# A change to a kernel

A Trainium2 kernel in raw Bass. Each change is traced through the code before it is run; then its result is given, and at the end why.

## The inputs

From the reference program:

~~~python
kernel_name = 'mk_decoder_postln_d1_seqx_r8_eb86b8'
~~~

The reference program's inputs, by name, type and shape:

~~~text
x: float32 [8, 128, 512]
ctx_4096: float32 [8, 128, 512]
mask_1x1xSxS2_ff0: float32 [1, 1, 128, 128]
L0_attn_w_in: float32 [1284, 512]
L0_attn_conv_w: float32 [768, 4]
L0_attn_conv_b: float32 [768]
L0_attn_A_log: float32 [4]
L0_attn_D: float32 [4]
L0_attn_dt_bias: float32 [4]
L0_attn_w_out: float32 [512, 512]
L0_attn_ln1_w: float32 [512]
L0_attn_ln2_w: float32 [512]
L0_attn_gate_w: float32 [1792, 512]
L0_attn_up_w: float32 [1792, 512]
L0_attn_down_w: float32 [512, 1792]
L0_xattn_Wq: float32 [4096, 512]
L0_xattn_Wk: float32 [1024, 512]
L0_xattn_Wv: float32 [1024, 512]
L0_xattn_Wo: float32 [512, 4096]
L0_xattn_q_norm_w: float32 [128]
L0_xattn_k_norm_w: float32 [128]
L0_ffn_router_w: float32 [4, 512]
L0_ffn_A: float32 [4, 16, 512]
L0_ffn_B: float32 [4, 512, 16]
~~~

## The kernel

This version passes the check below. Parts that the changes do not touch are left out, as marked.

~~~python
from contextlib import ExitStack
import concourse.bass as bass
from concourse import mybir
B, L, DM = 8, 128, 512
P = 128
KT = DM // P
HALF = 4
NTOK = HALF * L
NH, DSTATE, DCONV = 4, 128, 4
NCONV = 6
NPIECE = NCONV + NH
INTER = 1792
MLP_IT = INTER // (2 * P)
GROUPS, GH, HD = 8, 4, 128
NE, RANK = 4, 16
EPS = 1e-5
LORA_SCALE = 4.0
ATANH_TERMS = 8
def build_program(nc, x, ctx_t, mask, consts, chan, rows, w_dt, w_in, w_out, w_gu, w_dn,
                  w_q, w_kv, w_o, w_ra, w_b, out):
    fp32 = mybir.dt.float32
    f32r = mybir.dt.float32r
    bf16 = mybir.dt.bfloat16
    ALU = mybir.AluOpType
    ACT = mybir.ActivationFunctionType
    X = mybir.AxisListType.X
    ctx = ExitStack()
    with ctx:
        def sb(where, name, shape, dt=fp32):
            return where.enter_context(nc.sbuf_tensor(name, shape, dt))
        def sem(name):
            return ctx.enter_context(nc.semaphore(name))
        def f32(ap):
            return ap.bitcast(fp32)
# ... lines 35 to 37 left out
        w_hi = sb(ctx, "w_hi", [P, 5120], f32r)
        w_lo = sb(ctx, "w_lo", [P, 5120], f32r)
# ... lines 40 to 53 left out
        with ExitStack() as m:
# ... lines 55 to 58 left out
            cw = sb(m, "cw", [P, NCONV * DCONV + NCONV])
            a2 = sb(m, "a2", [P, NH])
            d2 = sb(m, "d2", [P, NH])
            dt_sb = sb(m, "dt_sb", [P, B * NH])
            sp = sb(m, "sp", [P, 7, HALF * NH])
            pre = sb(m, "pre", [P, 2, HALF, L + DCONV - 1])
            cbuf = sb(m, "cbuf", [P, 3, NTOK])
            th = sb(m, "th", [P, 3, NTOK])
            xbc = sb(m, "xbc", [P, 2, NCONV, NTOK])
            dt_row = sb(m, "dt_row", [NH, NTOK])
            diag_d = sb(m, "diag_d", [P, NH, L])
            zt = sb(m, "zt", [P, NH, B * L])
            xtok = sb(m, "xtok", [P, 2, P])
# ... lines 72 to 119 left out
        bank = [ctx.enter_context(nc.psum_tensor(f"bank{i}", [P, 512], fp32)) for i in range(8)]
# ... lines 121 to 146 left out
        setup_v, setup_a, setup_p = sem("setup_v"), sem("setup_a"), sem("setup_p")
        in_mm, conv_ev, conv_c, conv_th, conv_out = (sem("in_mm"), sem("conv_ev"), sem("conv_c"),
                                                     sem("conv_th"), sem("conv_out"))
        z_th, z_out = sem("z_th"), sem("z_out")
        dt_mm, dt_ev, dt_t = sem("dt_mm"), sem("dt_ev"), sem("dt_t")
        dt_a, dt_exp_done, dt_done, diag_done = sem("dt_a"), sem("dt_exp_done"), sem("dt_done"), sem("diag_done")
# ... lines 153 to 158 left out
        vch = sem("vch")
# ... lines 160 to 175 left out
        OUT_COL = 0
        DN_COL, GU_COL = 2048, 3072
        WKV_COL = 0
        WQ_COL = [1024, 1536, 3072, 3584]
        OUT_BANK = [6, 6, 6, 6, 6, 7, 6, 7]
        WQ_SLOT = [1, 3, 4, 5]
        WO_COL = [2048, 2560, 4096, 4608]
        RAC = NE + NE * RANK
        def kv_bank(g, n, j):
            return bank[2 + j % 2] if isinstance(g, int) and g == n == 0 else bank[2]
        def mamba_raw(p):
            return raw_b[:, (p - 4) * 512:(p - 3) * 512] if 4 <= p < 8 else raw_a[:, p % 8 * 512:(p % 8 + 1) * 512]
        @block.sync
        def _(sp_eng):
            def load_x(b):
                sp_eng.dma_start(res[:, b, :], x[b]).then_inc(ld_x[b], 16)
# ... lines 192 to 278 left out
        def _(pe):
            mm = nc.tensor.matmul
            def mm3(o, l_hi, l_lo, r_hi, r_lo, first, last):
                mm(o, l_hi, r_hi, start=first, stop=False)
                mm(o, l_hi, r_lo, start=False, stop=False)
                return mm(o, l_lo, r_hi, start=False, stop=last)
            def norm_t(i, banks):
                pe.wait_ge(n_x, i + 1)
                if i >= 2:
                    pe.wait_ge(n_lo, i - 1)
                for k in range(KT):
                    t = nc.tensor.transpose(banks[i % 2][:, k * P:(k + 1) * P],
                                            xn[:, i % 2, k * P:(k + 1) * P], ident)
                t.then_inc(n_t, 1)
            order = [(n, p) for n in range(2) for p in range(NPIECE)]
            def in_step(f):
                n, p = order[f]
                pe.wait_ge(win_l, p + 1)
                pe.wait_ge(n_lo, 4 * n + 4)
                if f >= 2:
                    pn, pp = order[f - 2]
                    if pp < NCONV:
                        pe.wait_ge(conv_ev, NCONV * pn + pp + 1)
                    else:
                        pe.wait_ge(z_out, NH * pn + pp - NCONV + 1)
                for k in range(KT):
                    c0 = p * 512 + k * P
                    tok = slice(n * NTOK, (n + 1) * NTOK)
                    t = mm3(bank[f % 2][:, :], w_hi[:, c0:c0 + P], w_lo[:, c0:c0 + P],
                            act_hi[:, k, tok], act_lo[:, k, tok], k == 0, k == KT - 1)
                t.then_inc(in_mm, 1)
            def dt_step(n):
                pe.wait_ge(dt_w, 2)
                pe.wait_ge(n_lo, 4 * n + 4)
                if n:
                    pe.wait_ge(dt_a, 1)
                for k in range(KT):
                    t = mm3(bank[6][0:NH, :], wdt_hi[:, k * NH:(k + 1) * NH], wdt_lo[:, k * NH:(k + 1) * NH],
                            act_hi[:, k, n * NTOK:(n + 1) * NTOK], act_lo[:, k, n * NTOK:(n + 1) * NTOK],
                            k == 0, k == KT - 1)
                t.then_inc(dt_mm, 1)
            def dt_turn(n):
                pe.wait_ge(dt_ev, n + 1)
                for j in range(HALF):
                    t = nc.tensor.transpose(bank[6][:, j * NH:(j + 1) * NH], dt_row[:, j * L:(j + 1) * L],
                                            ident[0:NH, 0:NH])
                t.then_inc(dt_t, 1)
            def ssm1(b):
                n, tok = b // HALF, slice(b % HALF * L, (b % HALF + 1) * L)
                pe.wait_ge(conv_out, NCONV * n + NCONV)
                if b:
                    pe.wait_ge(xt_ev, b)
                nc.tensor.transpose(bank[7][:, 0:P], xbc[:, n, 0, tok], ident).then_inc(xt_mm, 1)
                pe.wait_ge(md_done, b + 1)
                if b:
                    pe.wait_ge(exp_done, b)
                mm(bank[2][:, :], strict, md[:, b % 2, :, :], start=True, stop=True).then_inc(cum_mm, 1)
                if b >= 2:
                    pe.wait_ge(att_done, b - 1)
                mm(bank[3 + b % 2][:, :], xbc[:, n, 1, tok], xbc[:, n, 2:6, tok], start=True, stop=True).then_inc(sc_mm, 1)
            def ssm2(b):
                pe.wait_ge(att_done, b + 1)
                pe.wait_ge(xt_ev, b + 1)
                if b:
                    pe.wait_ge(y1_done, b)
                mm(bank[5][:, :], xtok[:, b % 2, :], att[:, :, :], start=True, stop=True).then_inc(y_mm, 1)
            def out_step(b):
                pe.wait_ge(wout_l, 4)
                pe.wait_ge(ylo_done, b + 1)
                if b == 5:
                    pe.wait_ge(xt_ev, 8)
                elif b:
                    pe.wait_ge(o_add, b if b < 6 else b - 1)
                for k in range(NH):
                    c0 = OUT_COL + k * 512
                    t = mm3(bank[OUT_BANK[b]][:, :], y_hi[:, b % 4, k, :], y_lo[:, b % 4, k, :],
                            w_hi[:, c0:c0 + 512], w_lo[:, c0:c0 + 512], k == 0, k == NH - 1)
                t.then_inc(o_mm, 1)
# ... lines 357 to 359 left out
            tb = (bank[0], bank[1])
            in_step(0)
            dt_step(0)
            in_step(1)
            dt_turn(0)
            for f in range(2, 6):
                in_step(f)
            for i in range(4, 8):
                norm_t(i, (bank[2], bank[3]))
                in_step(i + 2)
            dt_step(1)
            in_step(10)
            dt_turn(1)
            ssm1(0)
            in_step(11)
            ssm1(1)
            in_step(12)
            ssm2(0)
            ssm1(2)
            in_step(13)
            ssm2(1)
            ssm1(3)
            in_step(14)
            ssm2(2)
            in_step(15)
            ssm2(3)
            in_step(16)
            in_step(17)
            ssm1(4)
            in_step(18)
            ssm1(5)
            in_step(19)
            ssm2(4)
            pe.wait_ge(dt_a, 2)
            out_step(0)
            ssm1(6)
            ssm2(5)
            out_step(1)
            ssm1(7)
            ssm2(6)
            out_step(2)
            ssm2(7)
            out_step(3)
            pe.wait_ge(z_out, 8)
            for i in range(8, 12):
                norm_t(i, tb)
                out_step(i - 4)
            norm_t(12, tb)
            pe.wait_ge(y1_done, 8)
            def gu_step(c, k, n, turn=None):
                m_i = 2 * n + k
                pe.wait_ge(gu_l, 4 * c + 2 * k + 2)
# ... lines 412 to 659 left out
        def _(act):
            A = nc.scalar.activation
            def square(i):
                if i < 8:
                    act.wait_ge(ld_x[i], 16)
                else:
                    act.wait_ge(o_add, i - 7)
                if i >= 1:
                    act.wait_ge(n_ssq, i)
                A(junk[:, :], res[:, i % 8, :], ACT.Square, accum_out=stat[:, i:i + 1]).then_inc(n_ssq, 1)
            def norm_hi(i, banks):
                act.wait_ge(n_t, i + 1)
                b = i % 8
                A(act_hi[:, :, b * L:(b + 1) * L], banks[i % 2][:, :].rearrange("p (k n) -> p k n", k=KT),
                  ACT.Copy).then_inc(n_hi, 1)
            def win_hi(p):
                act.wait_ge(ld_win[p % 8], 16 * (p // 8 + 1))
                A(w_hi[:, p * 512:(p + 1) * 512], mamba_raw(p), ACT.Copy).then_inc(win_h, 1)
# ... lines 678 to 693 left out
            def in_evac(f):
                n, p = order[f]
                act.wait_ge(in_mm, f + 1)
                if p < NCONV:
                    q = NCONV * n + p
                    if q == 0:
                        act.wait_ge(setup_v, 4)
                    if q >= 2:
                        act.wait_ge(conv_c, q - 1)
                    A(pre[:, q % 2, :, DCONV - 1:], bank[f % 2][:, :].rearrange("p (s n) -> p s n", s=HALF),
                      ACT.Copy)
                    if q >= 3:
                        act.wait_ge(conv_out, q - 2)
                    A(cbuf[:, q % 3, :], bank[f % 2][:, :], ACT.Identity,
                      bias=cw[:, NCONV * DCONV + p:NCONV * DCONV + p + 1],
                      scale=cw[:, p * DCONV + DCONV - 1:p * DCONV + DCONV]).then_inc(conv_ev, 1)
                else:
                    i = NH * n + p - NCONV
                    if i >= 1:
                        act.wait_ge(z_out, i)
                    A(th[:, 0, :], bank[f % 2][:, :], ACT.Tanh, scale=0.5).then_inc(z_th, 1)
            def conv_tanh(q):
                act.wait_ge(conv_c, q + 1)
                if q >= 2:
                    act.wait_ge(conv_out, q - 1)
                A(th[:, 1 + q % 2, :], cbuf[:, q % 3, :], ACT.Tanh).then_inc(conv_th, 1)
            def dt_evac(n):
                act.wait_ge(dt_mm, n + 1)
                if n:
                    act.wait_ge(dt_t, n)
                A(dt_row[:, :], bank[6][0:NH, :], ACT.Copy).then_inc(dt_ev, 1)
            def dt_exp(n):
                act.wait_ge(dt_a, n + 1)
                A(sp[:, 2, :], sp[:, 1, :], ACT.Exp).then_inc(dt_exp_done, 1)
            def x_evac(b):
                act.wait_ge(xt_mm, b + 1)
                if b >= 2:
                    act.wait_ge(y_mm, b - 1)
                A(xtok[:, b % 2, :], bank[7][:, 0:P], ACT.Copy).then_inc(xt_ev, 1)
            def decay(b):
                act.wait_ge(cum_mm, b + 1)
                if b == 0:
                    act.wait_ge(setup_v, 4)
                if b >= 2:
                    act.wait_ge(att_done, b - 1)
                for h in range(NH):
                    t = A(em[:, b % 2, h, :], bank[2][:, h * L:(h + 1) * L], ACT.Exp, scale=a2[:, h:h + 1])
                t.then_inc(exp_done, 1)
            def y_split(b):
                act.wait_ge(y1_done, b + 1)
                if b >= 4:
                    act.wait_ge(o_mm, b - 3)
                A(y_hi[:, b % 4, :, :], yb[:, b % 2, :, :], ACT.Copy).then_inc(yhi_done, 1)
            in_evac(0)
            win_hi(4)
            dt_evac(0)
            in_evac(1)
            conv_tanh(0)
            win_hi(5)
            square(4)
            in_evac(2)
            conv_tanh(1)
            win_hi(6)
            dt_exp(0)
            square(5)
            in_evac(3)
            conv_tanh(2)
            win_hi(7)
            square(6)
            in_evac(4)
            conv_tanh(3)
            win_hi(8)
            square(7)
            in_evac(5)
            conv_tanh(4)
            norm_hi(4, nb)
            win_hi(9)
            in_evac(6)
            conv_tanh(5)
            norm_hi(5, nb)
            in_evac(7)
            norm_hi(6, nb)
            in_evac(8)
            norm_hi(7, nb)
            in_evac(9)
            dt_evac(1)
            in_evac(10)
            x_evac(0)
            decay(0)
            conv_tanh(6)
            in_evac(11)
            x_evac(1)
            decay(1)
            dt_exp(1)
            conv_tanh(7)
            in_evac(12)
            x_evac(2)
            decay(2)
            conv_tanh(8)
            y_split(0)
            in_evac(13)
            x_evac(3)
            decay(3)
            conv_tanh(9)
            y_split(1)
            in_evac(14)
            conv_tanh(10)
            y_split(2)
            in_evac(15)
            def wout_hi(k):
                if k == 0:
                    act.wait_ge(ld_wout, 16)
                    act.wait_ge(in_mm, 14)
                A(w_hi[:, OUT_COL + k * 512:OUT_COL + (k + 1) * 512], raw_b[:, k * 512:(k + 1) * 512],
                  ACT.Copy).then_inc(wout_h, 1)
            wout_hi(0)
            wout_hi(1)
            conv_tanh(11)
            y_split(3)
            in_evac(16)
            wout_hi(2)
            wout_hi(3)
            in_evac(17)
            x_evac(4)
            decay(4)
            in_evac(18)
            x_evac(5)
            decay(5)
            in_evac(19)
            tb = (bank[0], bank[1])
            def gu_hi(c, i):
                act.wait_ge(ld_gu, 16 * c + 16)
                if isinstance(c, int) and c == 0:
                    act.wait_ge(in_mm, 20)
                else:
                    act.wait_ge(gu_mm, 4 * c)
                A(w_hi[:, GU_COL + i * 512:GU_COL + (i + 1) * 512], raw_a[:, i * 512:(i + 1) * 512],
                  ACT.Copy).then_inc(gu_h, 1)
            def dn_hi(c, i):
                act.wait_ge(ld_dn, 16 * c + 16)
                if not (isinstance(c, int) and c == 0):
                    act.wait_ge(o_mm, 8 + 8 * c)
                A(w_hi[:, DN_COL + i * 512:DN_COL + (i + 1) * 512], raw_b[:, i * 512:(i + 1) * 512],
                  ACT.Copy).then_inc(dn_h, 1)
            gu_hi(0, 0)
            y_split(4)
            square(8)
            x_evac(6)
            decay(6)
            gu_hi(0, 1)
            y_split(5)
            x_evac(7)
            decay(7)
            square(9)
            gu_hi(0, 2)
            y_split(6)
            square(10)
            y_split(7)
            gu_hi(0, 3)
            for i in range(8, 12):
                square(i + 3)
                norm_hi(i, tb)
            square(15)
            norm_hi(12, tb)
            def silu(c, m_i):
                act.wait_ge(gu_mm, 4 * c + m_i + 1)
                if not (isinstance(c, int) and 4 * c + m_i < 2):
                    act.wait_ge(h_done, 4 * c + m_i - 1)
                A(sg[:, m_i % 2, :], bank[(2, 4)[m_i % 2]][:, :], ACT.Silu).then_inc(silu_done, 1)
# ... lines 863 to 1077 left out
        def _(pool):
            TT = nc.gpsimd.tensor_tensor
            def lo(dst, src, hi, done):
                TT(dst, src, f32(hi), ALU.subtract).then_inc(done, 1)
            def rsqrt(i):
                pool.wait_ge(n_var, i + 1)
                TT(rstd[:, i:i + 1], var[:, i:i + 1], pow_m[:, 0:1], ALU.pow).then_inc(n_rstd, 1)
            def win_rest(p):
                pool.wait_ge(win_h, p + 1)
                s = slice(p * 512, (p + 1) * 512)
                lo(w_lo[:, s], mamba_raw(p), w_hi[:, s], win_l)
            pool.wait_ge(setup_v, 2)
            nq = NCONV * DCONV + NCONV
            for i in range(4):
                rsqrt(i)
                if i == 3:
                    win_rest(0)
            win_rest(1)
            pool.wait_ge(setup_v, 4)
            pool.wait_ge(ld_small[0], 16)
            TT(diag_d[:, :, :], d2[:, :].unsqueeze(2).to_broadcast([P, NH, L]),
               ident.unsqueeze(1).to_broadcast([P, NH, L]), ALU.mult).then_inc(diag_done, 1)
            TT(qk_w[:, :], chan_sb[:, nq:nq + 1], chan_sb[:, nq + 1:nq + 2], ALU.mult).then_inc(setup_p, 1)
            for p in range(2, 6):
                win_rest(p)
            def decay_in(b):
                pool.wait_ge(dt_done, b // HALF + 1)
                if b == 0:
                    pool.wait_ge(ld_small[6], 16)
                if b >= 2:
                    pool.wait_ge(em_done, b - 1)
                    pool.wait_ge(cum_mm, b - 1)
                TT(md[:, b % 2, :, :], dt_sb[:, b * NH:(b + 1) * NH].unsqueeze(2).to_broadcast([P, NH, L]),
                   tri_half.unsqueeze(1).to_broadcast([P, NH, L]), ALU.mult).then_inc(md_done, 1)
            def decay_out(b):
                pool.wait_ge(exp_done, b + 1)
                TT(em[:, b % 2, :, :], em[:, b % 2, :, :], md[:, b % 2, :, :], ALU.mult).then_inc(em_done, 1)
            def y_rest(b):
                pool.wait_ge(yhi_done, b + 1)
                lo(y_lo[:, b % 4, :, :], yb[:, b % 2, :, :], y_hi[:, b % 4, :, :], ylo_done)
            for i in range(4, 8):
                rsqrt(i)
                win_rest(i + 2)
            decay_in(0)
            decay_in(1)
            def wout_rest(k):
                pool.wait_ge(wout_h, k + 1)
                s = slice(OUT_COL + k * 512, OUT_COL + (k + 1) * 512)
                lo(w_lo[:, s], raw_b[:, k * 512:(k + 1) * 512], w_hi[:, s], wout_l)
# ... lines 1127 to 1129 left out
            decay_in(3)
            decay_out(2)
            y_rest(0)
            decay_out(3)
            y_rest(1)
            decay_in(4)
            y_rest(2)
            wout_rest(0)
            wout_rest(1)
            decay_in(5)
            y_rest(3)
            wout_rest(2)
            wout_rest(3)
            def gu_rest(c, i):
                pool.wait_ge(gu_h, 4 * c + i + 1)
                s = slice(GU_COL + i * 512, GU_COL + (i + 1) * 512)
                lo(w_lo[:, s], raw_a[:, i * 512:(i + 1) * 512], w_hi[:, s], gu_l)
# ... lines 1147 to 1149 left out
                lo(w_lo[:, s], raw_b[:, i * 512:(i + 1) * 512], w_hi[:, s], dn_l)
            decay_out(4)
            decay_in(6)
            decay_out(5)
            decay_in(7)
            gu_rest(0, 0)
            y_rest(4)
            decay_out(6)
            rsqrt(8)
            y_rest(5)
            decay_out(7)
            gu_rest(0, 1)
            rsqrt(9)
            gu_rest(0, 2)
            y_rest(6)
            rsqrt(10)
            y_rest(7)
            gu_rest(0, 3)
            for i in range(11, 16):
                rsqrt(i)
            def add_x(b):
                pool.wait_ge(ld_xre[b // HALF], 16)
                pool.wait_ge(n_x, 9 + b)
                TT(res[:, b, :], res[:, b, :], xre[:, b, :], ALU.add).then_inc(x_add, 1)
# ... lines 1174 to 1272 left out
        def _(dve):
            V = nc.vector
            TT, STT, TS = V.tensor_tensor, V.scalar_tensor_tensor, V.tensor_scalar
            count = [0]
            def link(ins):
                count[0] += 1
                ins.then_inc(vch, 1)
                dve.wait_ge(vch, count[0])
            def lo(dst, src, hi, done):
                TT(dst, src, f32(hi), ALU.subtract).then_inc(done, 1)
            def rms_var(i):
                dve.wait_ge(n_ssq, i + 1)
                TS(var[:, i:i + 1], stat[:, i:i + 1], 1.0 / DM, EPS, ALU.mult, ALU.add).then_inc(n_var, 1)
            def rms_x(i):
                dve.wait_ge(n_rstd, i + 1)
                if i == 0:
                    dve.wait_ge(ld_small[1], 16)
                if i >= 2:
                    dve.wait_ge(n_t, i - 1)
                STT(xn[:, i % 2, :], res[:, i % 8, :], rstd[:, i:i + 1],
                    row_sb[:, i // 8 * DM:(i // 8 + 1) * DM], ALU.mult, ALU.mult).then_inc(n_x, 1)
            def norm_lo(i, banks):
                dve.wait_ge(n_hi, i + 1)
                b = i % 8
                lo(act_lo[:, :, b * L:(b + 1) * L], banks[i % 2][:, :].rearrange("p (k n) -> p k n", k=KT),
                   act_hi[:, :, b * L:(b + 1) * L], n_lo)
            nb = (bank[2], bank[3])
            V.memset(pre[:, :, :, :], 0.0).then_inc(setup_v, 1)
            V.memset(pow_m[:, :], -0.5).then_inc(setup_v, 1)
            rms_var(0)
            rms_var(1)
# ... lines 1304 to 1319 left out
            dve.wait_ge(setup_a, 1)
            TS(a2[:, :], a2[:, :], -2.0, None, ALU.mult)
            V.tensor_copy(sp[:, 6, 0:NH], row_sb[:, 2 * DM + 2 * NH:2 * DM + 3 * NH]).then_inc(setup_v, 1)
            def conv(q, beside=None):
                p = q % NCONV
                dve.wait_ge(conv_ev, q + 1)
                c = cbuf[:, q % 3, :].rearrange("p (s n) -> p s n", s=HALF)
                for k in (2, 1, 0):
                    t = STT(c, pre[:, q % 2, :, k:k + L], cw[:, p * DCONV + k:p * DCONV + k + 1], c,
                            ALU.mult, ALU.add)
                    if k == 0:
                        t.then_inc(conv_c, 1)
                    elif k == 1 and beside:
                        count[0] += 1
                        t.then_inc(vch, 1)
                        last_tap = count[0]
                        beside[0](beside[1])
                        dve.wait_ge(vch, last_tap)
                    else:
                        link(t)
            def conv_silu(q):
                dve.wait_ge(conv_th, q + 1)
                STT(xbc[:, q // NCONV, q % NCONV, :], th[:, 1 + q % 2, :], 1.0, cbuf[:, q % 3, :],
                    ALU.add, ALU.mult).then_inc(conv_out, 1)
            def z_silu(i):
                n, h = i // NH, i % NH
                f = NPIECE * n + NCONV + h
                dve.wait_ge(z_th, i + 1)
                STT(zt[:, h, n * NTOK:(n + 1) * NTOK], th[:, 0, :], 1.0, bank[f % 2][:, :], ALU.add, ALU.mult)\
                    .then_inc(z_out, 1)
            def dt_in(n):
                dve.wait_ge(dt_t, n + 1)
                bias = sp[:, 6, 0:NH].unsqueeze(1).to_broadcast([P, HALF, NH])
                link(TT(sp[:, 0, :].rearrange("p (b h) -> p b h", h=NH),
                        bank[6][:, 0:HALF * NH].rearrange("p (b h) -> p b h", h=NH), bias, ALU.add))
                link(TS(sp[:, 1, :], sp[:, 0, :], 0.0, None, ALU.min))
                link(TS(sp[:, 0, :], sp[:, 0, :], 0.0, None, ALU.max))
                link(TT(sp[:, 3, :], sp[:, 1, :], sp[:, 0, :], ALU.subtract))
                V.tensor_copy(sp[:, 1, :], sp[:, 3, :]).then_inc(dt_a, 1)
            def dt_out(n):
                dve.wait_ge(dt_exp_done, n + 1)
                link(TS(sp[:, 3, :], sp[:, 2, :], 2.0, None, ALU.add))
                link(V.reciprocal(sp[:, 4, :], sp[:, 3, :]))
                link(TT(sp[:, 3, :], sp[:, 2, :], sp[:, 4, :], ALU.mult))
                link(TT(sp[:, 4, :], sp[:, 3, :], sp[:, 3, :], ALU.mult))
                link(TS(sp[:, 5, :], sp[:, 4, :], 2.0 / (2 * ATANH_TERMS + 1), None, ALU.mult))
                for k in range(ATANH_TERMS - 1, 0, -1):
                    link(STT(sp[:, 5, :], sp[:, 5, :], 2.0 / (2 * k + 1), sp[:, 4, :], ALU.add, ALU.mult))
                link(STT(sp[:, 5, :], sp[:, 5, :], 2.0, sp[:, 3, :], ALU.add, ALU.mult))
                TT(dt_sb[:, n * HALF * NH:(n + 1) * HALF * NH], sp[:, 5, :], sp[:, 0, :], ALU.add)\
                    .then_inc(dt_done, 1)
            def att_mul(b):
                dve.wait_ge(em_done, b + 1)
                dve.wait_ge(sc_mm, b + 1)
                if b:
                    dve.wait_ge(y_mm, b)
                else:
                    dve.wait_ge(diag_done, 1)
                link(TT(att[:, :, :], em[:, b % 2, :, :], bank[3 + b % 2][:, :].rearrange("p (h n) -> p h n", h=NH),
                        ALU.mult))
                TT(att[:, :, :], att[:, :, :], diag_d[:, :, :], ALU.add).then_inc(att_done, 1)
            def y_out(b):
                dve.wait_ge(y_mm, b + 1)
                if b >= 2:
                    dve.wait_ge(ylo_done, b - 1)
                dve.wait_ge(z_out, NH * (b // HALF) + NH)
                TT(yb[:, b % 2, :, :], zt[:, :, b * L:(b + 1) * L],
                   bank[5][:, :].rearrange("p (h n) -> p h n", h=NH), ALU.mult).then_inc(y1_done, 1)
            def add_res(i, b, o):
                dve.wait_ge(o_mm, i + 1)
                TT(res[:, b, :], res[:, b, :], bank[o][:, :], ALU.add).then_inc(o_add, 1)
            tb = (bank[0], bank[1])
            conv(0)
            conv(1)
            conv_silu(0)
            dt_in(0)
            conv(2)
            conv_silu(1)
            rms_var(4)
            conv(3)
            conv_silu(2)
            rms_x(4)
            rms_var(5)
            conv(4)
            conv_silu(3)
            rms_x(5)
            rms_var(6)
            conv(5)
            norm_lo(4, nb)
            conv_silu(4)
            rms_x(6)
            rms_var(7)
            z_silu(0)
            conv_silu(5)
            norm_lo(5, nb)
            rms_x(7)
            z_silu(1)
            norm_lo(6, nb)
            z_silu(2)
            norm_lo(7, nb)
            z_silu(3)
            dt_out(0)
            conv(6)
            dt_in(1)
            conv_silu(6)
            att_mul(0)
            conv(7)
            att_mul(1)
            conv_silu(7)
            conv(8, (y_out, 0))
            att_mul(2)
            y_out(1)
            conv_silu(8)
            conv(9)
            att_mul(3)
            y_out(2)
            conv_silu(9)
            conv(10, (y_out, 3))
            dt_out(1)
            conv_silu(10)
            conv(11)
            conv_silu(11)
            z_silu(4)
            z_silu(5)
            att_mul(4)
            z_silu(6)
            z_silu(7)
            att_mul(5)
            y_out(4)
            add_res(0, 0, OUT_BANK[0])
            rms_var(8)
            y_out(5)
            att_mul(6)
            add_res(1, 1, OUT_BANK[1])
            rms_x(8)
            rms_var(9)
            y_out(6)
            att_mul(7)
            add_res(2, 2, OUT_BANK[2])
            rms_x(9)
            rms_var(10)
            y_out(7)
            add_res(3, 3, OUT_BANK[3])
            rms_x(10)
            rms_var(11)
            norm_lo(8, tb)
            add_res(4, 4, OUT_BANK[4])
            rms_x(11)
            rms_var(12)
            norm_lo(9, tb)
            add_res(5, 5, OUT_BANK[5])
            rms_var(13)
            norm_lo(10, tb)
            rms_x(12)
            add_res(6, 6, OUT_BANK[6])
            rms_var(14)
            norm_lo(11, tb)
            rms_x(13)
            add_res(7, 7, OUT_BANK[7])
            rms_var(15)
# ... lines 1480 to 1735 left out
_OUT = ((B, L, DM), "float32")
def kernel(x, ctx_4096, mask_1x1xSxS2_ff0, L0_attn_w_in, L0_attn_conv_w, L0_attn_conv_b, L0_attn_A_log,
# ... lines 1738 to 1748 left out
    cut = [0, 512, 1280, 1284]
# ... lines 1750 to 1782 left out
    args = {k: nc.dram_tensor(f"in_{k}", v.shape, mybir.dt.from_np(v.dtype), kind="ExternalInput").ap()
            for k, v in arrays.items()}
    o = nc.dram_tensor("out_0", _OUT[0], mybir.dt.float32, kind="ExternalOutput").ap()
# ... lines 1786 to 1789 left out
~~~

## The check

Each version is built for the chip and then run in the instruction-level simulator with its race detector on. The run must end, and the outputs must be finite and agree with the reference within bounds. A version can fail by a data race, a semaphore race, a deadlock, NaN or inf, wrong values, a read of memory that it has not written, or a refusal by the build. The simulator fills memory that was never written with NaN and refuses most reads of bytes that still belong to an earlier tile. The race detector takes semaphore waits and drains, with what follows from them, as order. Queue order serves between TensorE's matmuls and transposes, except in the row-tile case below; on another engine it does not order a compute instruction's write after an earlier compute instruction's read, whatever the distance. It also counts as data races, when nothing orders them, two engines on one PSUM bank and 32-partition quadrant, reads included; two matmuls from different row tiles of one tiling mode into one bank and quadrant; and two Pool instructions in which different Q7 cores both read or both write the same 16 partitions, the cores being counted from each operand's start partition. A wait on an engine's compute instruction covers its earlier compute instructions. Most reads of SBUF or PSUM bytes last written under another tensor's name are refused, padding included.

## Change 1, to the kernel above

~~~diff
--- before.py
+++ after.py
@@ -60,12 +60,11 @@
             a2 = sb(m, "a2", [P, NH])
             d2 = sb(m, "d2", [P, NH])
             dt_sb = sb(m, "dt_sb", [P, B * NH])
-            sp = sb(m, "sp", [P, 7, HALF * NH])
-            pre = sb(m, "pre", [P, 2, HALF, L + DCONV - 1])
+            sp = sb(m, "sp", [P, 7, B * NH])
             cbuf = sb(m, "cbuf", [P, 3, NTOK])
             th = sb(m, "th", [P, 3, NTOK])
             xbc = sb(m, "xbc", [P, 2, NCONV, NTOK])
-            dt_row = sb(m, "dt_row", [NH, NTOK])
+            dt_row = sb(m, "dt_row", [NH, B * L])
             diag_d = sb(m, "diag_d", [P, NH, L])
             zt = sb(m, "zt", [P, NH, B * L])
             xtok = sb(m, "xtok", [P, 2, P])
@@ -178,6 +177,7 @@
         WKV_COL = 0
         WQ_COL = [1024, 1536, 3072, 3584]
         OUT_BANK = [6, 6, 6, 6, 6, 7, 6, 7]
+        IN_BANK = [4, 5, 0, 1, 4, 5, 0, 1, 4, 5, 0, 1, 6, 0, 1, 6, 0, 1, 0, 1]
         WQ_SLOT = [1, 3, 4, 5]
         WO_COL = [2048, 2560, 4096, 4608]
         RAC = NE + NE * RANK
@@ -295,32 +295,35 @@
                 n, p = order[f]
                 pe.wait_ge(win_l, p + 1)
                 pe.wait_ge(n_lo, 4 * n + 4)
-                if f >= 2:
-                    pn, pp = order[f - 2]
+                if f == 12:
+                    pe.wait_ge(dt_ev, 2)
+                elif f >= 4:
+                    before = max(e for e in range(f) if IN_BANK[e] == IN_BANK[f])
+                    pn, pp = order[before]
                     if pp < NCONV:
-                        pe.wait_ge(conv_ev, NCONV * pn + pp + 1)
+                        pe.wait_ge(conv_c, NCONV * pn + pp + 1)
                     else:
                         pe.wait_ge(z_out, NH * pn + pp - NCONV + 1)
                 for k in range(KT):
                     c0 = p * 512 + k * P
                     tok = slice(n * NTOK, (n + 1) * NTOK)
-                    t = mm3(bank[f % 2][:, :], w_hi[:, c0:c0 + P], w_lo[:, c0:c0 + P],
+                    t = mm3(bank[IN_BANK[f]][:, :], w_hi[:, c0:c0 + P], w_lo[:, c0:c0 + P],
                             act_hi[:, k, tok], act_lo[:, k, tok], k == 0, k == KT - 1)
                 t.then_inc(in_mm, 1)
             def dt_step(n):
                 pe.wait_ge(dt_w, 2)
                 pe.wait_ge(n_lo, 4 * n + 4)
                 if n:
-                    pe.wait_ge(dt_a, 1)
+                    pe.wait_ge(dt_ev, 1)
                 for k in range(KT):
                     t = mm3(bank[6][0:NH, :], wdt_hi[:, k * NH:(k + 1) * NH], wdt_lo[:, k * NH:(k + 1) * NH],
                             act_hi[:, k, n * NTOK:(n + 1) * NTOK], act_lo[:, k, n * NTOK:(n + 1) * NTOK],
                             k == 0, k == KT - 1)
                 t.then_inc(dt_mm, 1)
-            def dt_turn(n):
-                pe.wait_ge(dt_ev, n + 1)
-                for j in range(HALF):
-                    t = nc.tensor.transpose(bank[6][:, j * NH:(j + 1) * NH], dt_row[:, j * L:(j + 1) * L],
+            def dt_turn():
+                pe.wait_ge(dt_ev, 2)
+                for b in range(B):
+                    t = nc.tensor.transpose(bank[7][:, b * NH:(b + 1) * NH], dt_row[:, b * L:(b + 1) * L],
                                             ident[0:NH, 0:NH])
                 t.then_inc(dt_t, 1)
             def ssm1(b):
@@ -328,6 +331,8 @@
                 pe.wait_ge(conv_out, NCONV * n + NCONV)
                 if b:
                     pe.wait_ge(xt_ev, b)
+                else:
+                    pe.wait_ge(dt_a, 1)
                 nc.tensor.transpose(bank[7][:, 0:P], xbc[:, n, 0, tok], ident).then_inc(xt_mm, 1)
                 pe.wait_ge(md_done, b + 1)
                 if b:
@@ -335,19 +340,25 @@
                 mm(bank[2][:, :], strict, md[:, b % 2, :, :], start=True, stop=True).then_inc(cum_mm, 1)
                 if b >= 2:
                     pe.wait_ge(att_done, b - 1)
+                elif b:
+                    pe.wait_ge(z_out, 3)
                 mm(bank[3 + b % 2][:, :], xbc[:, n, 1, tok], xbc[:, n, 2:6, tok], start=True, stop=True).then_inc(sc_mm, 1)
             def ssm2(b):
                 pe.wait_ge(att_done, b + 1)
                 pe.wait_ge(xt_ev, b + 1)
                 if b:
                     pe.wait_ge(y1_done, b)
+                else:
+                    pe.wait_ge(z_out, 4)
                 mm(bank[5][:, :], xtok[:, b % 2, :], att[:, :, :], start=True, stop=True).then_inc(y_mm, 1)
             def out_step(b):
                 pe.wait_ge(wout_l, 4)
                 pe.wait_ge(ylo_done, b + 1)
                 if b == 5:
                     pe.wait_ge(xt_ev, 8)
-                elif b:
+                elif b == 0:
+                    pe.wait_ge(conv_c, 2 * NCONV)
+                else:
                     pe.wait_ge(o_add, b if b < 6 else b - 1)
                 for k in range(NH):
                     c0 = OUT_COL + k * 512
@@ -360,50 +371,55 @@
             tb = (bank[0], bank[1])
             in_step(0)
             dt_step(0)
-            in_step(1)
-            dt_turn(0)
-            for f in range(2, 6):
-                in_step(f)
-            for i in range(4, 8):
-                norm_t(i, (bank[2], bank[3]))
-                in_step(i + 2)
+            for i in range(4):
+                norm_t(4 + i, (bank[2], bank[3]))
+                in_step(1 + i)
+            in_step(5)
             dt_step(1)
+            in_step(6)
+            dt_turn()
+            in_step(7)
+            in_step(8)
+            in_step(9)
+            ssm1(0)
             in_step(10)
-            dt_turn(1)
-            ssm1(0)
+            ssm1(1)
             in_step(11)
-            ssm1(1)
-            in_step(12)
             ssm2(0)
             ssm1(2)
-            in_step(13)
+            in_step(12)
             ssm2(1)
             ssm1(3)
+            in_step(13)
+            ssm2(2)
             in_step(14)
-            ssm2(2)
+            ssm2(3)
             in_step(15)
-            ssm2(3)
             in_step(16)
             in_step(17)
+            out_step(0)
             ssm1(4)
             in_step(18)
+            out_step(1)
             ssm1(5)
             in_step(19)
             ssm2(4)
-            pe.wait_ge(dt_a, 2)
-            out_step(0)
+            out_step(2)
             ssm1(6)
             ssm2(5)
-            out_step(1)
+            pe.wait_ge(z_out, 8)
+            norm_t(8, tb)
+            out_step(3)
             ssm1(7)
+            norm_t(9, tb)
             ssm2(6)
-            out_step(2)
+            out_step(4)
             ssm2(7)
-            out_step(3)
-            pe.wait_ge(z_out, 8)
-            for i in range(8, 12):
-                norm_t(i, tb)
-                out_step(i - 4)
+            norm_t(10, tb)
+            out_step(5)
+            norm_t(11, tb)
+            out_step(6)
+            out_step(7)
             norm_t(12, tb)
             pe.wait_ge(y1_done, 8)
             def gu_step(c, k, n, turn=None):
@@ -697,21 +713,17 @@
                 if p < NCONV:
                     q = NCONV * n + p
                     if q == 0:
-                        act.wait_ge(setup_v, 4)
-                    if q >= 2:
-                        act.wait_ge(conv_c, q - 1)
-                    A(pre[:, q % 2, :, DCONV - 1:], bank[f % 2][:, :].rearrange("p (s n) -> p s n", s=HALF),
-                      ACT.Copy)
+                        act.wait_ge(setup_v, 3)
                     if q >= 3:
                         act.wait_ge(conv_out, q - 2)
-                    A(cbuf[:, q % 3, :], bank[f % 2][:, :], ACT.Identity,
+                    A(cbuf[:, q % 3, :], bank[IN_BANK[f]][:, :], ACT.Identity,
                       bias=cw[:, NCONV * DCONV + p:NCONV * DCONV + p + 1],
                       scale=cw[:, p * DCONV + DCONV - 1:p * DCONV + DCONV]).then_inc(conv_ev, 1)
                 else:
                     i = NH * n + p - NCONV
                     if i >= 1:
                         act.wait_ge(z_out, i)
-                    A(th[:, 0, :], bank[f % 2][:, :], ACT.Tanh, scale=0.5).then_inc(z_th, 1)
+                    A(th[:, 0, :], bank[IN_BANK[f]][:, :], ACT.Tanh, scale=0.5).then_inc(z_th, 1)
             def conv_tanh(q):
                 act.wait_ge(conv_c, q + 1)
                 if q >= 2:
@@ -719,11 +731,9 @@
                 A(th[:, 1 + q % 2, :], cbuf[:, q % 3, :], ACT.Tanh).then_inc(conv_th, 1)
             def dt_evac(n):
                 act.wait_ge(dt_mm, n + 1)
-                if n:
-                    act.wait_ge(dt_t, n)
-                A(dt_row[:, :], bank[6][0:NH, :], ACT.Copy).then_inc(dt_ev, 1)
-            def dt_exp(n):
-                act.wait_ge(dt_a, n + 1)
+                A(dt_row[:, n * NTOK:(n + 1) * NTOK], bank[6][0:NH, :], ACT.Copy).then_inc(dt_ev, 1)
+            def dt_exp():
+                act.wait_ge(dt_a, 1)
                 A(sp[:, 2, :], sp[:, 1, :], ACT.Exp).then_inc(dt_exp_done, 1)
             def x_evac(b):
                 act.wait_ge(xt_mm, b + 1)
@@ -733,7 +743,7 @@
             def decay(b):
                 act.wait_ge(cum_mm, b + 1)
                 if b == 0:
-                    act.wait_ge(setup_v, 4)
+                    act.wait_ge(setup_v, 3)
                 if b >= 2:
                     act.wait_ge(att_done, b - 1)
                 for h in range(NH):
@@ -744,61 +754,61 @@
                 if b >= 4:
                     act.wait_ge(o_mm, b - 3)
                 A(y_hi[:, b % 4, :, :], yb[:, b % 2, :, :], ACT.Copy).then_inc(yhi_done, 1)
+            square(4)
+            square(5)
             in_evac(0)
+            norm_hi(4, nb)
             win_hi(4)
             dt_evac(0)
             in_evac(1)
+            norm_hi(5, nb)
             conv_tanh(0)
             win_hi(5)
-            square(4)
+            square(6)
             in_evac(2)
+            norm_hi(6, nb)
             conv_tanh(1)
             win_hi(6)
-            dt_exp(0)
-            square(5)
+            square(7)
             in_evac(3)
+            norm_hi(7, nb)
             conv_tanh(2)
             win_hi(7)
-            square(6)
             in_evac(4)
             conv_tanh(3)
             win_hi(8)
-            square(7)
             in_evac(5)
             conv_tanh(4)
-            norm_hi(4, nb)
+            dt_evac(1)
             win_hi(9)
             in_evac(6)
             conv_tanh(5)
-            norm_hi(5, nb)
+            dt_exp()
             in_evac(7)
-            norm_hi(6, nb)
             in_evac(8)
-            norm_hi(7, nb)
             in_evac(9)
-            dt_evac(1)
-            in_evac(10)
             x_evac(0)
             decay(0)
+            in_evac(10)
+            x_evac(1)
+            decay(1)
             conv_tanh(6)
             in_evac(11)
-            x_evac(1)
-            decay(1)
-            dt_exp(1)
-            conv_tanh(7)
-            in_evac(12)
             x_evac(2)
             decay(2)
-            conv_tanh(8)
+            conv_tanh(7)
             y_split(0)
-            in_evac(13)
+            in_evac(12)
             x_evac(3)
             decay(3)
+            conv_tanh(8)
+            y_split(1)
+            in_evac(13)
             conv_tanh(9)
-            y_split(1)
+            y_split(2)
             in_evac(14)
             conv_tanh(10)
-            y_split(2)
+            y_split(3)
             in_evac(15)
             def wout_hi(k):
                 if k == 0:
@@ -809,16 +819,17 @@
             wout_hi(0)
             wout_hi(1)
             conv_tanh(11)
-            y_split(3)
             in_evac(16)
             wout_hi(2)
             wout_hi(3)
             in_evac(17)
             x_evac(4)
             decay(4)
+            square(8)
             in_evac(18)
             x_evac(5)
             decay(5)
+            square(9)
             in_evac(19)
             tb = (bank[0], bank[1])
             def gu_hi(c, i):
@@ -835,24 +846,27 @@
                     act.wait_ge(o_mm, 8 + 8 * c)
                 A(w_hi[:, DN_COL + i * 512:DN_COL + (i + 1) * 512], raw_b[:, i * 512:(i + 1) * 512],
                   ACT.Copy).then_inc(dn_h, 1)
+            y_split(4)
             gu_hi(0, 0)
-            y_split(4)
-            square(8)
             x_evac(6)
             decay(6)
+            square(10)
+            y_split(5)
             gu_hi(0, 1)
-            y_split(5)
+            norm_hi(8, tb)
             x_evac(7)
             decay(7)
-            square(9)
+            square(11)
+            norm_hi(9, tb)
+            y_split(6)
             gu_hi(0, 2)
-            y_split(6)
-            square(10)
             y_split(7)
+            square(12)
+            norm_hi(10, tb)
             gu_hi(0, 3)
-            for i in range(8, 12):
-                square(i + 3)
-                norm_hi(i, tb)
+            square(13)
+            norm_hi(11, tb)
+            square(14)
             square(15)
             norm_hi(12, tb)
             def silu(c, m_i):
@@ -1086,22 +1100,30 @@
                 pool.wait_ge(win_h, p + 1)
                 s = slice(p * 512, (p + 1) * 512)
                 lo(w_lo[:, s], mamba_raw(p), w_hi[:, s], win_l)
-            pool.wait_ge(setup_v, 2)
+            pool.wait_ge(setup_v, 1)
             nq = NCONV * DCONV + NCONV
             for i in range(4):
                 rsqrt(i)
                 if i == 3:
                     win_rest(0)
             win_rest(1)
-            pool.wait_ge(setup_v, 4)
+            pool.wait_ge(setup_v, 3)
             pool.wait_ge(ld_small[0], 16)
             TT(diag_d[:, :, :], d2[:, :].unsqueeze(2).to_broadcast([P, NH, L]),
                ident.unsqueeze(1).to_broadcast([P, NH, L]), ALU.mult).then_inc(diag_done, 1)
             TT(qk_w[:, :], chan_sb[:, nq:nq + 1], chan_sb[:, nq + 1:nq + 2], ALU.mult).then_inc(setup_p, 1)
-            for p in range(2, 6):
+            rsqrt(4)
+            win_rest(2)
+            rsqrt(5)
+            win_rest(3)
+            win_rest(4)
+            rsqrt(6)
+            win_rest(5)
+            rsqrt(7)
+            for p in range(6, 10):
                 win_rest(p)
             def decay_in(b):
-                pool.wait_ge(dt_done, b // HALF + 1)
+                pool.wait_ge(dt_done, 1)
                 if b == 0:
                     pool.wait_ge(ld_small[6], 16)
                 if b >= 2:
@@ -1115,9 +1137,6 @@
             def y_rest(b):
                 pool.wait_ge(yhi_done, b + 1)
                 lo(y_lo[:, b % 4, :, :], yb[:, b % 2, :, :], y_hi[:, b % 4, :, :], ylo_done)
-            for i in range(4, 8):
-                rsqrt(i)
-                win_rest(i + 2)
             decay_in(0)
             decay_in(1)
             def wout_rest(k):
@@ -1130,14 +1149,14 @@
             decay_in(3)
             decay_out(2)
             y_rest(0)
+            decay_in(4)
             decay_out(3)
             y_rest(1)
-            decay_in(4)
+            decay_in(5)
             y_rest(2)
             wout_rest(0)
+            y_rest(3)
             wout_rest(1)
-            decay_in(5)
-            y_rest(3)
             wout_rest(2)
             wout_rest(3)
             def gu_rest(c, i):
@@ -1150,22 +1169,24 @@
                 lo(w_lo[:, s], raw_b[:, i * 512:(i + 1) * 512], w_hi[:, s], dn_l)
             decay_out(4)
             decay_in(6)
+            rsqrt(8)
             decay_out(5)
             decay_in(7)
+            rsqrt(9)
+            y_rest(4)
             gu_rest(0, 0)
-            y_rest(4)
             decay_out(6)
-            rsqrt(8)
+            rsqrt(10)
             y_rest(5)
+            gu_rest(0, 1)
             decay_out(7)
-            gu_rest(0, 1)
-            rsqrt(9)
+            rsqrt(11)
+            y_rest(6)
             gu_rest(0, 2)
-            y_rest(6)
-            rsqrt(10)
             y_rest(7)
+            rsqrt(12)
             gu_rest(0, 3)
-            for i in range(11, 16):
+            for i in range(13, 16):
                 rsqrt(i)
             def add_x(b):
                 pool.wait_ge(ld_xre[b // HALF], 16)
@@ -1297,7 +1318,6 @@
                 lo(act_lo[:, :, b * L:(b + 1) * L], banks[i % 2][:, :].rearrange("p (k n) -> p k n", k=KT),
                    act_hi[:, :, b * L:(b + 1) * L], n_lo)
             nb = (bank[2], bank[3])
-            V.memset(pre[:, :, :, :], 0.0).then_inc(setup_v, 1)
             V.memset(pow_m[:, :], -0.5).then_inc(setup_v, 1)
             rms_var(0)
             rms_var(1)
@@ -1320,21 +1340,17 @@
             dve.wait_ge(setup_a, 1)
             TS(a2[:, :], a2[:, :], -2.0, None, ALU.mult)
             V.tensor_copy(sp[:, 6, 0:NH], row_sb[:, 2 * DM + 2 * NH:2 * DM + 3 * NH]).then_inc(setup_v, 1)
-            def conv(q, beside=None):
-                p = q % NCONV
+            def conv(q):
+                n, p = q // NCONV, q % NCONV
                 dve.wait_ge(conv_ev, q + 1)
                 c = cbuf[:, q % 3, :].rearrange("p (s n) -> p s n", s=HALF)
+                raw = bank[IN_BANK[NPIECE * n + p]][:, :].rearrange("p (s n) -> p s n", s=HALF)
                 for k in (2, 1, 0):
-                    t = STT(c, pre[:, q % 2, :, k:k + L], cw[:, p * DCONV + k:p * DCONV + k + 1], c,
-                            ALU.mult, ALU.add)
+                    late = DCONV - 1 - k
+                    t = STT(c[:, :, late:], raw[:, :, 0:L - late], cw[:, p * DCONV + k:p * DCONV + k + 1],
+                            c[:, :, late:], ALU.mult, ALU.add)
                     if k == 0:
                         t.then_inc(conv_c, 1)
-                    elif k == 1 and beside:
-                        count[0] += 1
-                        t.then_inc(vch, 1)
-                        last_tap = count[0]
-                        beside[0](beside[1])
-                        dve.wait_ge(vch, last_tap)
                     else:
                         link(t)
             def conv_silu(q):
@@ -1345,19 +1361,19 @@
                 n, h = i // NH, i % NH
                 f = NPIECE * n + NCONV + h
                 dve.wait_ge(z_th, i + 1)
-                STT(zt[:, h, n * NTOK:(n + 1) * NTOK], th[:, 0, :], 1.0, bank[f % 2][:, :], ALU.add, ALU.mult)\
+                STT(zt[:, h, n * NTOK:(n + 1) * NTOK], th[:, 0, :], 1.0, bank[IN_BANK[f]][:, :], ALU.add, ALU.mult)\
                     .then_inc(z_out, 1)
-            def dt_in(n):
-                dve.wait_ge(dt_t, n + 1)
-                bias = sp[:, 6, 0:NH].unsqueeze(1).to_broadcast([P, HALF, NH])
+            def dt_in():
+                dve.wait_ge(dt_t, 1)
+                bias = sp[:, 6, 0:NH].unsqueeze(1).to_broadcast([P, B, NH])
                 link(TT(sp[:, 0, :].rearrange("p (b h) -> p b h", h=NH),
-                        bank[6][:, 0:HALF * NH].rearrange("p (b h) -> p b h", h=NH), bias, ALU.add))
+                        bank[7][:, 0:B * NH].rearrange("p (b h) -> p b h", h=NH), bias, ALU.add))
                 link(TS(sp[:, 1, :], sp[:, 0, :], 0.0, None, ALU.min))
                 link(TS(sp[:, 0, :], sp[:, 0, :], 0.0, None, ALU.max))
                 link(TT(sp[:, 3, :], sp[:, 1, :], sp[:, 0, :], ALU.subtract))
                 V.tensor_copy(sp[:, 1, :], sp[:, 3, :]).then_inc(dt_a, 1)
-            def dt_out(n):
-                dve.wait_ge(dt_exp_done, n + 1)
+            def dt_out():
+                dve.wait_ge(dt_exp_done, 1)
                 link(TS(sp[:, 3, :], sp[:, 2, :], 2.0, None, ALU.add))
                 link(V.reciprocal(sp[:, 4, :], sp[:, 3, :]))
                 link(TT(sp[:, 3, :], sp[:, 2, :], sp[:, 4, :], ALU.mult))
@@ -1366,8 +1382,7 @@
                 for k in range(ATANH_TERMS - 1, 0, -1):
                     link(STT(sp[:, 5, :], sp[:, 5, :], 2.0 / (2 * k + 1), sp[:, 4, :], ALU.add, ALU.mult))
                 link(STT(sp[:, 5, :], sp[:, 5, :], 2.0, sp[:, 3, :], ALU.add, ALU.mult))
-                TT(dt_sb[:, n * HALF * NH:(n + 1) * HALF * NH], sp[:, 5, :], sp[:, 0, :], ALU.add)\
-                    .then_inc(dt_done, 1)
+                TT(dt_sb[:, :], sp[:, 5, :], sp[:, 0, :], ALU.add).then_inc(dt_done, 1)
             def att_mul(b):
                 dve.wait_ge(em_done, b + 1)
                 dve.wait_ge(sc_mm, b + 1)
@@ -1389,91 +1404,90 @@
                 dve.wait_ge(o_mm, i + 1)
                 TT(res[:, b, :], res[:, b, :], bank[o][:, :], ALU.add).then_inc(o_add, 1)
             tb = (bank[0], bank[1])
+            for i in (4, 5):
+                rms_var(i)
+                rms_x(i)
             conv(0)
+            norm_lo(4, nb)
             conv(1)
+            norm_lo(5, nb)
             conv_silu(0)
-            dt_in(0)
+            rms_var(6)
+            rms_x(6)
             conv(2)
+            norm_lo(6, nb)
             conv_silu(1)
-            rms_var(4)
+            rms_var(7)
+            rms_x(7)
             conv(3)
+            norm_lo(7, nb)
             conv_silu(2)
-            rms_x(4)
-            rms_var(5)
             conv(4)
             conv_silu(3)
-            rms_x(5)
-            rms_var(6)
             conv(5)
-            norm_lo(4, nb)
             conv_silu(4)
-            rms_x(6)
-            rms_var(7)
             z_silu(0)
+            dt_in()
             conv_silu(5)
-            norm_lo(5, nb)
-            rms_x(7)
             z_silu(1)
-            norm_lo(6, nb)
+            dt_out()
             z_silu(2)
-            norm_lo(7, nb)
             z_silu(3)
-            dt_out(0)
+            att_mul(0)
             conv(6)
-            dt_in(1)
             conv_silu(6)
-            att_mul(0)
+            att_mul(1)
             conv(7)
-            att_mul(1)
+            y_out(0)
             conv_silu(7)
-            conv(8, (y_out, 0))
             att_mul(2)
+            conv(8)
             y_out(1)
             conv_silu(8)
+            att_mul(3)
             conv(9)
-            att_mul(3)
             y_out(2)
             conv_silu(9)
-            conv(10, (y_out, 3))
-            dt_out(1)
+            conv(10)
+            y_out(3)
             conv_silu(10)
             conv(11)
             conv_silu(11)
             z_silu(4)
             z_silu(5)
+            add_res(0, 0, OUT_BANK[0])
             att_mul(4)
+            rms_var(8)
             z_silu(6)
-            z_silu(7)
-            att_mul(5)
-            y_out(4)
-            add_res(0, 0, OUT_BANK[0])
-            rms_var(8)
-            y_out(5)
-            att_mul(6)
             add_res(1, 1, OUT_BANK[1])
             rms_x(8)
+            att_mul(5)
             rms_var(9)
-            y_out(6)
-            att_mul(7)
+            z_silu(7)
+            y_out(4)
             add_res(2, 2, OUT_BANK[2])
             rms_x(9)
             rms_var(10)
-            y_out(7)
+            att_mul(6)
+            y_out(5)
+            norm_lo(8, tb)
             add_res(3, 3, OUT_BANK[3])
             rms_x(10)
             rms_var(11)
-            norm_lo(8, tb)
+            att_mul(7)
+            norm_lo(9, tb)
+            y_out(6)
+            rms_x(11)
             add_res(4, 4, OUT_BANK[4])
-            rms_x(11)
             rms_var(12)
-            norm_lo(9, tb)
+            y_out(7)
+            norm_lo(10, tb)
             add_res(5, 5, OUT_BANK[5])
             rms_var(13)
-            norm_lo(10, tb)
+            norm_lo(11, tb)
             rms_x(12)
             add_res(6, 6, OUT_BANK[6])
             rms_var(14)
-            norm_lo(11, tb)
             rms_x(13)
             add_res(7, 7, OUT_BANK[7])
             rms_var(15)
~~~

### Trace

1. Hunks in order.
- Allocations: `pre` goes, `sp` becomes [P,7,32], `dt_row` [4,1024].
- `IN_BANK` spreads in_step over banks 4, 5, 0, 1, 6.
- PE: in_step waits on `conv_c`/`z_out`/`dt_ev`; one `dt_turn` into bank 7; new waits in ssm1, ssm2 and out_step; new issue order.
- ACT: no `pre` copy; `setup_v` 3; `dt_evac` halves; one `dt_exp`; new order of squares, norm_hi, y_split and gu_hi.
- Pool: `setup_v` 1 and 3, one `dt_done`, new order.
- DVE: memset removed, conv taps read PSUM directly, one `dt_in`/`dt_out`, new order.

2. Space: per partition `pre` frees 2*4*131*4 = 4192 B, `sp` adds 7*16*4 = 448 B, `dt_row` adds 2048 B. The total shrinks.

3. `setup_v`: removing the first increment moves `pow_m` to 1 and the `sp[:, 6, 0:NH]` copy from 4 to 3. The printed waits become 1 and 3. One other increment lies in left-out lines; nothing is guessed about it.

4. Do banks recycle safely in in_step? f=4 takes bank 4 after f=0: `conv_c` 1. f=10 takes bank 0 after f=6 (z0): `z_out` 1. f=12 takes bank 6 after both dt evacuations: `dt_ev` 2. f=15 waits `conv_c` 9, f=19 `z_out` 6. `conv(q)` itself waits `conv_ev`, so `conv_c` covers the ACT read as well. Closed by `pe.wait_ge(conv_c, NCONV * pn + pp + 1)` and its z branch.

5. Do the other users of those banks collide? ssm1(0) writes bank 3 after dt_step(1) waited `n_lo` 8. ssm1(1) writes bank 4 after `z_out` 3 (f=8); ssm2(0) writes bank 5 after `z_out` 4 (f=9). Bank 7 passes from dt_turn to ssm1(0) by `pe.wait_ge(dt_a, 1)`. out_step(0) takes bank 6 after `conv_c` 12, which is f=15. norm_t(8) takes bank 0 after `z_out` 8. These accesses are ordered.

6. Conv arithmetic: tap k has late = 3-k. The old `pre` held three zeros in front, so `pre[k+t]` equals raw[t-late], zero for t<late. The new slice `c[:, :, late:]` with `raw[:, :, 0:L - late]` adds the same terms. Each STT has one PSUM tensor input and SBUF for the other. k=2 and k=1 are linked, so the in-place chain is ordered, which the Trainium skill's VectorE page requires for same-engine read-after-write.

7. dt path: `dt_evac(0)` and `(1)` fill columns 0:512 and 512:1024 before dt_turn waits `dt_ev` 2. The eight transposes write columns 0:32 of bank 7 and dt_in reads `0:B*NH` = 32. `sp[:, 6, 0:NH]` is written in setup. All rows used by dt_out are 32 wide and written first.

8. First trips of the new order. DVE rms_var(4) needs square(4), now ACT's first in this section; rms_x(4) needs Pool rsqrt(4), after win_rest(1). norm_t(4) then in_step(1) follow. rms_x(6) needs rsqrt(6), behind win_rest(4), which needs win_hi(4); ACT issues that after norm_hi(4). No cycle is seen there.

9. Middle trip. DVE att_mul(1) waits `y_mm` 1, from ssm2(0) after in_step(11), whose wait `z_out` 2 is met. att_mul(2) waits `y_mm` 2: ssm2(1) waits `y1_done` 1, and y_out(0) precedes att_mul(2). conv(11) needs in_evac(15), behind y_split(3), and y_out(3) precedes it on DVE. These close (Pool lines 1127 to 1129 are left out).

10. Tail, through square(11). DVE z_silu(6) needs in_evac(18), behind square(8), which needs `o_add` 1; add_res(0) comes earlier on DVE. norm_lo(8) needs norm_hi(8), behind y_split(5); y_out(5) precedes norm_lo(8). rms_var(11) needs square(11), behind decay(7) from ssm1(7); that needs `att_done` 6 and `exp_done` 7, already reachable. norm_lo(9) needs norm_hi(9), right after square(11), with norm_t(9) waiting only `n_x` 10 and `n_lo` 8. Reachable.

11. Does the next stretch also close? ACT now issues `norm_hi(9, tb)`, `y_split(6)`, `gu_hi(0, 2)`, `y_split(7)`, `square(12)`, `norm_hi(10, tb)`. DVE issues `norm_lo(9, tb)`, `y_out(6)`, `rms_x(11)`, add_res(4), `rms_var(12)`, `y_out(7)`.
- y_split(6) waits `y1_done` 7: y_out(6) provides it.
- add_res(4) waits `o_mm` 5: out_step(4) follows ssm2(6) on PE and can run.
- rms_var(12) waits `n_ssq` 13. Every square(i) adds one and waits for i first, so the thirteenth increment is square(12).
- square(12) is issued on ACT after y_split(7), which does `act.wait_ge(y1_done, b + 1)`, value 8.
- The eighth `y1_done` increment is y_out(7), issued on DVE after rms_var(12).

12. Can anything else break the ring? `y1_done` is incremented only by y_out, once per call; seven calls precede rms_var(12). `n_ssq` stands at 12 after square(11). Both waits stop their own in-order queue: DVE holds at `n_ssq` >= 13, ACT at `y1_done` >= 8. In the old order y_out(7) came before rms_var(11) and rms_var(12), so this dependence on y_split(7) was met. Now neither can be met.

13. The remaining places: PE ssm2(7) needs `y1_done` 7 and `att_done` 8, so it completes, then norm_t(10) may run. Pool stops at y_rest(7), which needs `yhi_done` 8. None of them feeds `y1_done` or `n_ssq`.

14. Forecast: no earlier race or wrong value was found in the printed lines. The ring between ACT's y_split(7) ahead of square(12) and DVE's rms_var(12) ahead of y_out(7) is fixed by program order and holds on every schedule, so the run should stop in a deadlock.

Verdict before the run: it deadlocks (chance of passing: 2 in 100).

### Result

The version deadlocked.

~~~text
DeadlockException: Deadlock detected!
simulate(): machine quiescent with 16 timeline(s) still parked — deadlock:
  core 0 I-2989: parked on SemWait { wait: SyncWait { sync_type: semaphore, id: 191, ant_name: Some("y1_done"), wait_mode: sem_ge_imm, wait_value: Some(8), wait_reg: None }, receive_overhead_ns: 4 }
  core 0 I-3925: parked on SemWait { wait: SyncWait { sync_type: semaphore, id: 192, ant_name: Some("yhi_done"), wait_mode: sem_ge_imm, wait_value: Some(8), wait_reg: None }, receive_overhead_ns: 35 }
  core 0 I-4608: parked on SemWait { wait: SyncWait { sync_type: semaphore, id: 136, ant_name: Some("n_ssq"), wait_mode: sem_ge_imm, wait_value: Some(13), wait_reg: None }, receive_overhead_ns: 7 }
[cut]
~~~

## Trying a fix

Step 11 found this ring: the `y1_done` 8 wait is ACT's y_split(7), the `n_ssq` 13 wait is DVE's rms_var(12), and `yhi_done` 8 is Pool's y_rest(7) behind them. The message is cut. `y_out(7)` must precede `rms_var(12)`; this swap leaves ACT's new order.

~~~diff
--- before.py
+++ after.py
@@ -1480,6 +1480,6 @@
             rms_x(11)
             add_res(4, 4, OUT_BANK[4])
+            y_out(7)
             rms_var(12)
-            y_out(7)
             norm_lo(10, tb)
             add_res(5, 5, OUT_BANK[5])
~~~

y_out(7) needs `y_mm` 8, `ylo_done` 6 and `z_out` 8. ssm2(7) follows out_step(4), which needs only `o_add` 4, and Pool's y_rest(5) stands before its stop. ACT then passes y_split(7) and square(12), so rms_var(12) proceeds. No count or space changes. Norms 10 and 11 and out_step(5) to out_step(7) also close in the printed order. The remaining risk is a race or value fault in the previously unreached tail. Chance of passing: 90 in 100.

The patched version passed the check.

The pass confirms that the swap cures the ring, and that the tail behind it holds in the simulator; the patched version was not run on a chip. It adds no wait and gives up the change's early `rms_var(12)`. "Must precede" is too strong: ACT's `square(12)` ahead of `y_split(7)` is another place (not run). Nor does `out_step(4)` need "only `o_add` 4": it also waits for `wout_l` 4 and `ylo_done` 5.

## Why change 1 failed

The deciding rule comes from the code: each queue stops at an unmet wait, so two queues hang when each waits for an instruction behind the other's current wait. Before the change, `y_out(7)` stood ahead of `rms_var(11)` and `rms_var(12)` on DVE. The Trainium skill's hang page names unsatisfiable semaphore waits as a cause, so a chip would hang too (not run).

The trace in hindsight. The forecast was right. Step 11 decided it by setting both engines' orders side by side, and step 12 confirmed the counts.

Steps 11 to 13 hold, and step 13's stop at `y_rest(7)` agrees with the parked `yhi_done` 8.

Step 3 left one `setup_v` increment unseen, and step 9 rested partly on left-out Pool lines. The stop shows that the run got past the waits that depend on them. The patched version's pass settles for the simulator, not the chip, the bank hand-overs of steps 4 and 5, the conv slices of step 6 and the dt path of step 7, since it keeps those lines.

To carry over. When instructions are reordered on an in-order engine queue, list the queues side by side through the last trips, and follow each wait to the instruction that makes its increment and to the waits in front of that instruction. No such chain, over two queues or more, may lead back to an increment issued behind the first wait on its own queue.
